# A change to a kernel

A Trainium2 kernel in raw Bass. Each change is traced through the code before it is run; then its result is given, and at the end why.

## The inputs

From the reference program:

~~~python
kernel_name = 'mk_seq_preln_d1_jaxref_r8_1a4e0c'
~~~

The reference program's inputs, by name, type and shape:

~~~text
L0_attn_x: float32 [1, 2048, 128]
L0_attn_W_spin: float32 [128, 128]
L0_attn_b_spin: float32 [128]
L0_attn_W_global: float32 [128, 128]
L0_attn_W_J: float32 [128, 128]
L0_attn_beta: float32 [1]
L0_ffn_w_ln1: float32 [128]
L0_ffn_Wq: float32 [128, 1024]
L0_ffn_Wkva: float32 [128, 48]
L0_ffn_Wkvb: float32 [16, 512]
L0_ffn_Wo: float32 [1024, 128]
L0_ffn_w_ln2: float32 [128]
L0_ffn_Wgate: float32 [128, 8]
L0_ffn_expert_bias: float32 [8]
L0_ffn_Wg: float32 [8, 128, 64]
L0_ffn_Wu: float32 [8, 128, 64]
L0_ffn_Wd: float32 [8, 64, 128]
L0_ffn_sWg: float32 [1, 128, 64]
L0_ffn_sWu: float32 [1, 128, 64]
L0_ffn_sWd: float32 [1, 64, 128]
~~~

## The kernel

This version passes the check below. Parts that the changes do not touch are left out, as marked.

~~~python
from contextlib import ExitStack
import concourse.bass as bass
from concourse import mybir
from concourse.alu_op_type import AluOpType as ALU
F32 = mybir.dt.float32
F32R = mybir.dt.float32r
U32 = mybir.dt.uint32
ACT = mybir.ActivationFunctionType
AX = mybir.AxisListType
P = 128
N = 2048
NB = N // P
GB = 4
NG = NB // GB
BANK = 512
H = 16
HG = 4
LAT = 16
ROPE = 32
NOPE = 32
KD = LAT + ROPE
VW = 32
E = 8
EI = 64
EPS = 1e-5
BIG = 1e30
SCALE_A = 1.0 / float(P) ** 0.5
SCALE_B = 0.125
SLOTS = 8
ST_BANKS = 3
def plan_attention():
    def prepare(i):
        return [("xr", i), ("qp", i, 0), ("qp", i, 1)] + [("tk", i)] + [("tq", i, g) for g in range(4)]
    def maxima(i):
        return [("mx", i, h, c) for h in range(H) for c in range(i // 4 + 1)]
    plan = prepare(0) + prepare(1) + maxima(0) + [("nm", 0)]
    late = []
    slot = 0
    waiting = None
    for i in range(NB):
        quads = [(g, q) for g in range(4) for q in range(i // 4 + 1)]
        count = len(quads)
        early = max(1, (count * 7) // 10)
        prep = prepare(i + 2) if i + 2 < NB else []
        maxi = maxima(i + 1) if i + 1 < NB else []
        for n, (g, q) in enumerate(quads):
            plan.append(("st", i, g, q))
            if waiting:
                plan.append(waiting)
                _, wi, wg, wq = waiting
                if wq == wi // 4:
                    late.append((slot + 1, ("yt", wi, wg)))
                    if wg == 3:
                        late += [(slot + 2, ("yn", wi)), (slot + 3, ("yo", wi))]
            waiting = ("av", i, g, q)
            plan += maxi[min(n, early) * len(maxi) // early:min(n + 1, early) * len(maxi) // early]
            if n + 1 == early and maxi:
                plan.append(("nm", i + 1))
            plan += prep[n * len(prep) // count:(n + 1) * len(prep) // count]
            plan += [s for at, s in late if at == slot]
            late = [x for x in late if x[0] > slot]
            slot += 1
    plan.append(waiting)
    plan += [s for _, s in late]
    plan += [("yt", NB - 1, 3), ("yn", NB - 1), ("yo", NB - 1)]
    return plan
def build(nc, x, w_spin, b_spin, w_global, w_j, beta, w_ln1, w_ln2, w_nope, w_all, w_kv, w_out,
          w_gate, e_bias, w_eg, w_eu, w_ed, w_sd, ident, future, iota, cos, sin, out):
    plan = plan_attention()
    empties = {"xr": "act", "qp": "dve", "tq": "act", "tk": "act", "nm": "act", "yt": "dve", "yn": "act", "yo": "dve"}
    turn, emptied, tally = {}, [], {"act": 0, "dve": 0}
    max_no, tile_no, av_no = {}, {}, {}
    for step in plan:
        if step[0] in empties:
            who = empties[step[0]]
            tally[who] += 1
            turn[step] = len(emptied)
            emptied.append((who, tally[who]))
        elif step[0] == "mx":
            max_no[step] = len(max_no)
        elif step[0] == "st":
            _, i, g, q = step
            for j in range(4 * q, min(4 * q + 4, i + 1)):
                tile_no[i, g, j] = len(tile_no)
        elif step[0] == "av":
            av_no[step] = len(av_no)
    av_of_tile = {}
    for (_, i, g, q), a in av_no.items():
        for j in range(4 * q, min(4 * q + 4, i + 1)):
            av_of_tile[tile_no[i, g, j]] = a
    ctx = ExitStack()
    with ctx:
        def sb(name, shape, dt=F32):
            return ctx.enter_context(nc.sbuf_tensor(name, shape, dt))
        def sem(name):
            return ctx.enter_context(nc.semaphore(name))
        psum = ctx.enter_context(nc.psum_tensor("psum", [P, 8, BANK], F32))
        wsp = sb("wsp", [P, P]); wgl = sb("wgl", [P, P]); wj = sb("wj", [P, P])
        bsp = sb("bsp", [P, 1]); bet = sb("bet", [P, 1]); ln1 = sb("ln1", [P, 1]); ln2 = sb("ln2", [P, 1])
        wnope = sb("wnope", [P, 4, P]); wall = sb("wall", [P, H + 1, KD]); wkv = sb("wkv", [P, 4, LAT])
        wout = sb("wout", [P, 4, P]); wgate = sb("wgate", [P, E]); ebias = sb("ebias", [P, E])
        weg = sb("weg", [P, E + 1, EI]); weu = sb("weu", [P, E + 1, EI])
        wed = sb("wed", [P, E // 2, P]); wsd = sb("wsd", [EI, P])
        idn = sb("idn", [P, P]); fut = sb("fut", [P, P]); iot = sb("iot", [P, E])
        cs = sb("cs", [P, NB, ROPE]); sn = sb("sn", [P, NB, ROPE])
        idr = sb("idr", [P, P], F32R); futr = sb("futr", [P, P], F32R)
        half_neg = sb("half_neg", [P, NB])
        kv_diag = sb("kv_diag", [P, 4, HG * LAT])
        wvo = sb("wvo", [P, 2, P])
        X = sb("X", [P, NB, P]); X1 = X; Y = sb("Y", [P, NB, P]); YR = sb("YR", [P, NB, P])
        stats = sb("stats", [P, NB, 6]); mom = sb("mom", [P, NB, 2]); var_e = sb("var_e", [P, NB]); rstd = sb("rstd", [P, NB])
        xn = YR
        xnT = sb("xnT", [P, N]); sT = sb("sT", [P, N]); s_tok = sb("s_tok", [P, NB, P]); sg = Y
        mean_parts = sb("mean_parts", [P, NG]); mean_sum = sb("mean_sum", [P, 1]); mean_b = sb("mean_b", [P, P]); gi = sb("gi", [P, P])
        eT = sb("eT", [P, 2, BANK])
        region = sb("region", [P, 2 * N + 2 * NB * BANK])
        prob = region[:, 0:2 * N].rearrange("p (a n) -> p a n", a=2)
        probT = region[:, 2 * N:2 * N + 2 * NB * BANK].rearrange("p (a m n) -> p a m n", a=2, m=NB)
        nmax = sb("nmax", [P, NB]); nbias = sb("nbias", [P, NB]); rsum = sb("rsum", [P, NB]); rden = sb("rden", [P, NB])
        oT = sb("oT", [P, BANK]); z = sb("z", [P, BANK]); th = sb("th", [P, BANK])
        stats1 = sb("stats1", [P, NB, 6]); mom1 = sb("mom1", [P, NB, 2])
        ve1 = sb("ve1", [P, NB]); rs1 = sb("rs1", [P, NB]); sq1 = sb("sq1", [P, NB]); ms1 = sb("ms1", [P, NB]); me1 = sb("me1", [P, NB]); rr1 = sb("rr1", [P, NB])
        qT = sb("qT", [P, 3, H * P], F32R)
        kT = sb("kT", [P, 2, N], F32R)
        used = 0
        def take(count):
            nonlocal used
            used += count
            return region[:, used - count:used]
        val = sb("val", [P, NB, VW])
        pb = take(SLOTS * BANK).rearrange("p (s n) -> p s n", s=SLOTS)
        xrT = take(2 * P).rearrange("p (a n) -> p a n", a=2)
        rot1 = take(9 * ROPE).rearrange("p (h d) -> p h d", d=ROPE)
        rot2 = take(9 * ROPE).rearrange("p (h d) -> p h d", d=ROPE)
        qf = take(2 * (H + 1) * KD).rearrange("p (a h d) -> p a h d", a=2, d=KD)
        qs = take(2 * (H + 1) * 2 * KD).rearrange("p (a h c d) -> p a h c d", a=2, c=2, d=KD)
        ks = take(2 * 2 * 2 * KD).rearrange("p (a c r d) -> p a c r d", a=2, c=2, r=2)
        part_max = take(2 * H * 4).rearrange("p (a h c) -> p a h c", a=2, h=H)
        neg_max = take(H)
        acc_s = take(2 * BANK).rearrange("p (a n) -> p a n", a=2)
        ysum = take(H * (LAT + 1)).rearrange("p (h d) -> p h d", h=H)
        yden = take(H)
# ... lines 143 to 165 left out
        comb = take(NB * E).rearrange("p (b e) -> p b e", b=NB)
        tg = take(2 * BANK).rearrange("p (a n) -> p a n", a=2)
        ga = take(2 * BANK).rearrange("p (a n) -> p a n", a=2)
        gu = take(2 * BANK).rearrange("p (a n) -> p a n", a=2)
        hT = take(2 * 5 * BANK).rearrange("p (a k n) -> p a k n", a=2, k=5)
        comb_b = take(NB * E * EI).rearrange("p (b n) -> p b n", b=NB)
        res = take(2 * BANK).rearrange("p (a n) -> p a n", a=2)
        x_in = [sem(f"x_in{t}") for t in range(NG)]; w_in = sem("w_in"); w2_in = sem("w2_in")
        const_set = sem("const_set"); k_one_set = sem("k_one_set"); kv_zero = sem("kv_zero"); kv_placed = sem("kv_placed")
# ... lines 175 to 188 left out
        tile_filled = sem("tile_filled"); tile_exp = sem("tile_exp"); tile_masked = sem("tile_masked"); av_done = sem("av_done")
# ... lines 190 to 207 left out
        def tokens(t):
            return slice(t * BANK, (t + 1) * BANK)
        def group(t):
            return slice(t * GB, (t + 1) * GB)
        def bank4(b):
            return psum[:, b, :].rearrange("p (a c) -> p a c", a=GB)
        def misc(T):
            return psum[:, 6 + T % 2, :]
        def wait_emptied(eng, T):
            who, count = emptied[T]
            eng.wait_ge(act_emptied if who == "act" else dve_emptied, count)
        pairs = E // 2
        ROUTE_STEPS = 13
        @block.sync
        def _(sp):
# ... lines 223 to 229 left out
            for step in plan:
                if step[0] == "nm":
                    i = step[1]
                    wait_emptied(sp, turn[step])
                    sp.dma_start(qT[2 * KD:2 * KD + 1, i % 3, :].bitcast(F32), neg_maxT[:, :].bitcast(F32)).then_inc(max_row_in, 16)
            for t in range(NG):
                sp.wait_ge(res_ready, t + 1)
# ... lines 237 to 240 left out
        def _(pe):
            def transpose(dst, src):
                rows = src.shape[0]
                return nc.tensor.transpose(dst, src, idn[0:rows, 0:rows])
# ... lines 245 to 252 left out
            for t in range(NG):
                pe.wait_ge(xnT_ready, t + 1)
                if t >= 2:
                    pe.wait_ge(s_ready, t - 1)
                nc.tensor.matmul(psum[:, 6 + t % 2, :], wsp[:], xnT[:, tokens(t)], start=True, stop=True).then_inc(s_filled, 1)
            for t in range(NG):
                pe.wait_ge(s_ready, t + 1)
# ... lines 260 to 266 left out
            pe.wait_ge(mean_step, 3)
            nc.tensor.matmul(psum[:, 6, 0:P], mean_b[:], wgl[:], start=True, stop=True).then_inc(gi_filled, 1)
            def energy(t):
                pe.wait_ge(s_ready, NG)
                if t >= 2:
                    pe.wait_ge(z_ready, GB * (t - 1))
                elif t == 1:
                    pe.wait_ge(e_ready, 1)
                nc.tensor.matmul(psum[:, 7, :], wj[:], sT[:, tokens(t)], start=True, stop=True).then_inc(e_filled, 1)
            def probs_transposed(n):
                pe.wait_ge(exp_done, n + 1)
                for k in range(4):
                    if 4 * n + k >= 2:
                        pe.wait_ge(pT_ready, 4 * n + k - 1)
                    for m in range(4):
                        last = transpose(psum[:, 4 + k % 2, m * P:(m + 1) * P], prob[:, n % 2, (4 * k + m) * P:(4 * k + m + 1) * P])
                    last.then_inc(pT_filled, 1)
            def local_field(t, m0, m1):
                pe.wait_ge(pT_ready, 16 * (t + 1))
                if t == 0 and m0 == 0:
                    pe.wait_ge(gi_ready, 1)
                if t >= 1 and m0 == 0:
                    pe.wait_ge(oT_ready, t)
                for m in range(m0, m1):
                    last = nc.tensor.matmul(psum[:, 6, :], s_tok[:, m, :], probT[:, t % 2, m, :], start=(m == 0), stop=(m == NB - 1))
                if m1 == NB:
                    last.then_inc(o_filled, 1)
            def local_field_by_tokens(t):
                pe.wait_ge(oT_ready, t + 1)
                pe.wait_ge(e_ready, min(t + 2, NG))
                if t == NG - 1:
                    pe.wait_ge(z_ready, GB * (NG - 1))
                for u in range(GB):
                    last = transpose(psum[:, 7, u * P:(u + 1) * P], oT[:, u * P:(u + 1) * P])
                last.then_inc(ot_filled, 1)
# ... lines 302 to 304 left out
            for t in range(NG):
                for u in range(GB):
# ... lines 307 to 310 left out
                    for c in range(4):
                        last = nc.tensor.matmul(psum[:, c, :], eT[:, t % 2, u * P:(u + 1) * P], sT[:, tokens(c)], start=True, stop=True)
                    last.then_inc(sc_filled, 1)
                    if n >= 1:
                        probs_transposed(n - 1)
                    if t >= 1 and u >= 1:
                        local_field(t - 1, (0, 0, 5, 10)[u], (0, 5, 10, 16)[u])
                    if t == 0 and u == 2:
                        energy(1)
                    if t >= 1 and u == 3:
                        local_field_by_tokens(t - 1)
                        if t < NG - 1:
# ... lines 323 to 331 left out
            for k in range(4):
                last = nc.tensor.matmul(psum[:, 0, k * 64:(k + 1) * 64], wnope[:, k, :], kv_diag[:, k, :], start=True, stop=True)
            last.then_inc(absorb_filled, 1)
            for k in range(4):
                last = nc.tensor.matmul(psum[64 * (k % 2):64 * (k % 2) + 64, 1, (k // 2) * P:(k // 2 + 1) * P], kv_diag[:, k, :],
                                        wout[:, k, :], start=True, stop=True)
            last.then_inc(absorb_filled, 1)
            pe.wait_ge(absorb_ready, 2)
# ... lines 340 to 342 left out
            for step in plan:
                kind, i = step[0], step[1]
                T = turn.get(step)
                if T is not None and T >= 2:
                    wait_emptied(pe, T - 2)
                if kind == "xr":
                    pe.wait_ge(yr_ready, i + 1)
                    transpose(misc(T)[:, 0:P], YR[:, i, :]).then_inc(filled, 1)
                elif kind == "qp":
                    h0, h1 = ((0, 9), (9, H + 1))[step[2]]
                    wait_emptied(pe, turn["xr", i])
                    nc.tensor.matmul(misc(T)[:, 0:(h1 - h0) * KD], xrT[:, i % 2, :], wall[:, h0:h1, :], start=True, stop=True).then_inc(filled, 1)
                elif kind == "tk":
                    pe.wait_ge(q_split, i + 1)
                    for c in range(2):
                        last = transpose(misc(T)[0:2 * KD, c * P:(c + 1) * P], ks[:, i % 2, c, :, :])
                    last.then_inc(filled, 1)
                elif kind == "tq":
                    g = step[2]
                    for m in range(HG):
                        last = transpose(misc(T)[0:2 * KD, m * P:(m + 1) * P], qs[:, i % 2, HG * g + m, :, :])
                    last.then_inc(filled, 1)
                elif kind == "mx":
                    _, _, h, c = step
                    m = max_no[step]
                    if m >= 2:
                        pe.wait_ge(max_emptied, m - 1)
                    wait_emptied(pe, turn["tq", i, h // HG])
                    k0, k1 = c * BANK, min((c + 1) * BANK, (i + 1) * P)
                    diag = k1 == (i + 1) * P
                    last = nc.tensor.matmul(psum[:, 4 + m % 2, 0:k1 - k0], qT[0:2 * KD, i % 3, h * P:(h + 1) * P],
                                            kT[0:2 * KD, 0, k0:k1], start=True, stop=not diag)
                    if diag:
                        last = nc.tensor.matmul(psum[:, 4 + m % 2, k1 - k0 - P:k1 - k0], idr[:], futr[:], start=False, stop=True)
                    last.then_inc(max_filled, 1)
                elif kind == "nm":
                    pe.wait_ge(neg_max_ready, i + 1)
                    transpose(misc(T)[0:H, 0:P], neg_max[:, :]).then_inc(filled, 1)
                elif kind == "st":
                    _, _, g, q = step
                    if g == 0 and q == 0:
                        pe.wait_ge(max_row_in, 16 * (i + 1))
                    for j in range(4 * q, min(4 * q + 4, i + 1)):
                        n = tile_no[i, g, j]
                        if n >= ST_BANKS:
                            pe.wait_ge(tile_exp, n - ST_BANKS + 1)
                        cols = slice(g * BANK, (g + 1) * BANK)
                        nc.tensor.matmul(psum[:, n % ST_BANKS, :], kT[0:2 * KD + 1, 0, j * P:(j + 1) * P], qT[0:2 * KD + 1, i % 3, cols],
                                         start=True, stop=False)
                        nc.tensor.matmul(psum[:, n % ST_BANKS, :], kT[0:2 * KD, 1, j * P:(j + 1) * P], qT[0:2 * KD, i % 3, cols],
                                         start=False, stop=True).then_inc(tile_filled, 1)
                elif kind == "av":
                    _, _, g, q = step
                    unit = 4 * i + g
                    js = range(4 * q, min(4 * q + 4, i + 1))
                    if q == 0 and unit >= 1:
                        pe.wait_ge(acc_emptied, unit)
                    pe.wait_ge(tile_exp, tile_no[i, g, js[-1]] + 1)
                    if js[-1] == i:
                        pe.wait_ge(tile_masked, unit + 1)
                    for j in js:
                        r = 32 * (j % 4)
                        last = nc.tensor.matmul(psum[r:r + VW, 3, :], val[:, j, :], pb[:, tile_no[i, g, j] % SLOTS, :],
                                                start=(j < 4), stop=(j + 4 > i), skip_group_check=True)
                    last.then_inc(av_done, 1)
                elif kind == "yt":
                    g = step[2]
                    rows = 32 * min(4, i + 1)
                    pe.wait_ge(acc_emptied, 4 * i + g + 1)
                    for m in range(HG):
                        last = transpose(misc(T)[:, m * P:m * P + rows], acc_s[0:rows, g % 2, m * P:(m + 1) * P])
                    last.then_inc(filled, 1)
                elif kind == "yn":
                    pe.wait_ge(ynorm_ready, i + 1)
                    for k in range(2):
                        last = transpose(misc(T)[:, k * P:(k + 1) * P], ynorm[:, 8 * k:8 * k + 8, :])
                    last.then_inc(filled, 1)
                elif kind == "yo":
                    wait_emptied(pe, turn["yn", i])
                    for k in range(2):
                        last = nc.tensor.matmul(misc(T)[:, 0:P], yT[:, k, :], wvo[:, k, :], start=(k == 0), stop=(k == 1))
                    last.then_inc(filled, 1)
            T = len(emptied)
            for t in range(NG):
# ... lines 427 to 434 left out
                last.then_inc(xfT_filled, 1)
            pe.wait_ge(max_emptied, len(max_no))
            pe.wait_ge(tile_exp, len(tile_no))
            for t in range(NG):
                pe.wait_ge(xfT_ready, t + 1)
                for u in range(GB):
                    b = GB * t + u
                    last = nc.tensor.matmul(psum[:, 4, b * E:(b + 1) * E], xfT[:, b * P:(b + 1) * P], wgate[:], start=True, stop=True)
            last.then_inc(lg_filled, 1)
            def up(t, k):
# ... lines 445 to 447 left out
                rows = P if k < pairs else EI
                es = slice(2 * k, 2 * k + 2) if k < pairs else slice(E, E + 1)
                nc.tensor.matmul(psum[0:rows, m % 2, :], weg[:, es, :], xfT[:, tokens(t)], start=True, stop=True).then_inc(g_filled, 1)
                nc.tensor.matmul(psum[0:rows, 2 + m % 2, :], weu[:, es, :], xfT[:, tokens(t)], start=True, stop=True).then_inc(u_filled, 1)
                if k < pairs:
                    pe.wait_ge(comb_ready, t + 1)
# ... lines 454 to 457 left out
            def down(t):
# ... lines 459 to 464 left out
                for u in range(GB):
                    for k in range(5):
                        rows = P if k < pairs else EI
                        last = nc.tensor.matmul(psum[:, 6 + t % 2, u * P:(u + 1) * P], hT[0:rows, t % 2, k, u * P:(u + 1) * P],
                                                wed[:, k, :] if k < pairs else wsd[:], start=(k == 0), stop=(k == 4))
                last.then_inc(d_filled, 1)
            for t in range(NG):
                for k in range(5):
                    up(t, k)
                    if t >= 1 and k == 1:
                        down(t - 1)
            down(NG - 1)
        @block.scalar
        def _(act):
            act.wait_ge(w_in, W1)
            for t in range(NG):
                act.wait_ge(xnT_filled, t + 1)
                nc.scalar.copy(xnT[:, tokens(t)], psum[:, 4 + t % 2, :]).then_inc(xnT_ready, 1)
            for t in range(NG):
                act.wait_ge(s_filled, t + 1)
                nc.scalar.activation(sT[:, tokens(t)], psum[:, 6 + t % 2, :], ACT.Identity, bias=bsp[:],
                                     accum_out=mean_parts[:, t:t + 1]).then_inc(s_ready, 1)
            def energy(t):
                act.wait_ge(e_filled, t + 1)
                nc.scalar.copy(eT[:, t % 2, :], psum[:, 7, :]).then_inc(e_ready, 1)
            def probs_transposed(n):
                t, u = n // GB, n % GB
                if u == 0 and t >= 2:
                    act.wait_ge(o_filled, t - 1)
                for k in range(4):
                    act.wait_ge(pT_filled, 4 * n + k + 1)
                    nc.scalar.copy(probT[:, t % 2, 4 * k:4 * k + 4, u * P:(u + 1) * P], bank4(4 + k % 2)).then_inc(pT_ready, 1)
            def field_tanh(t):
                act.wait_ge(z_ready, GB * (t + 1))
                if t >= 1:
                    act.wait_ge(x1_ready, t)
                nc.scalar.activation(th[:], z[:], ACT.Tanh, scale=bet[:]).then_inc(th_ready, 1)
            energy(0)
            for t in range(NG):
                for u in range(GB):
                    n = GB * t + u
                    if n >= 1:
                        probs_transposed(n - 1)
                    act.wait_ge(bias_ready, n + 1)
                    nc.scalar.activation(prob[:, n % 2, :], psum[:, 0:4, :], ACT.Exp, bias=nbias[:, n:n + 1], scale=SCALE_A,
                                         accum_out=rsum[:, n:n + 1]).then_inc(exp_done, 1)
                    if t == 0 and u == 2:
                        energy(1)
                    if t >= 1 and u == 3:
                        field_tanh(t - 1)
                        if t < NG - 1:
                            energy(t + 1)
            probs_transposed(NB - 1)
            field_tanh(NG - 1)
            act.wait_ge(absorb_filled, 1)
            nc.scalar.copy(wall[:, 0:H, 0:LAT], psum[:, 0, 0:H * LAT].rearrange("p (h r) -> p h r", h=H)).then_inc(absorb_ready, 1)
            act.wait_ge(absorb_filled, 2)
            nc.scalar.copy(wvo[:], psum[:, 1, 0:2 * P].rearrange("p (k c) -> p k c", k=2)).then_inc(absorb_ready, 1)
            act.wait_ge(w2_in, W2)
            for step in plan:
                kind, i = step[0], step[1]
                T = turn.get(step)
                if T is not None and emptied[T][0] == "act":
                    act.wait_ge(filled, T + 1)
                if kind == "xr":
                    nc.scalar.activation(xrT[:, i % 2, :], misc(T)[:, 0:P], ACT.Copy, scale=ln1[:]).then_inc(act_emptied, 1)
                elif kind == "tk":
                    nc.scalar.copy(kT[0:2 * KD, 0, i * P:(i + 1) * P], misc(T)[0:2 * KD, 0:P])
                    nc.scalar.copy(kT[0:2 * KD, 1, i * P:(i + 1) * P], misc(T)[0:2 * KD, P:2 * P]).then_inc(act_emptied, 1)
                elif kind == "tq":
                    g = step[2]
                    nc.scalar.copy(qT[0:2 * KD, i % 3, g * BANK:(g + 1) * BANK], misc(T)[0:2 * KD, :]).then_inc(act_emptied, 1)
                elif kind == "nm":
                    if i >= 1:
                        act.wait_ge(max_row_in, 16 * i)
                    nc.scalar.copy(neg_maxT[:, :], misc(T)[0:H, 0:P]).then_inc(act_emptied, 1)
                elif kind == "st":
                    _, _, g, q = step
                    for j in range(4 * q, min(4 * q + 4, i + 1)):
                        n = tile_no[i, g, j]
                        act.wait_ge(tile_filled, n + 1)
                        if n >= SLOTS:
                            act.wait_ge(av_done, av_of_tile[n - SLOTS] + 1)
                        nc.scalar.activation(pb[:, n % SLOTS, :], psum[:, n % ST_BANKS, :], ACT.Exp, scale=SCALE_B).then_inc(tile_exp, 1)
                elif kind == "av":
                    _, _, g, q = step
                    if q == i // 4:
                        unit = 4 * i + g
                        rows = 32 * min(4, i + 1)
                        act.wait_ge(av_done, av_no[step] + 1)
                        if unit >= 2:
                            act.wait_ge(filled, turn["yt", (unit - 2) // 4, (unit - 2) % 4] + 1)
                        nc.scalar.copy(acc_s[0:rows, g % 2, :], psum[0:rows, 3, :]).then_inc(acc_emptied, 1)
                elif kind == "yn":
                    nc.scalar.copy(yT[:], misc(T)[:, 0:2 * P].rearrange("p (k c) -> p k c", k=2)).then_inc(act_emptied, 1)
            for t in range(NG):
                act.wait_ge(xfT_filled, t + 1)
                nc.scalar.activation(xfT[:, tokens(t)], psum[:, 6 + t % 2, :], ACT.Copy, scale=ln2[:]).then_inc(xfT_ready, 1)
            act.wait_ge(route, 3)
            nc.scalar.activation(pe_, lshift, ACT.Exp).then_inc(lexp_ready, 1)
            for t in range(NG):
                for k in range(5):
                    m = 5 * t + k
                    rows = P if k < pairs else EI
                    act.wait_ge(g_filled, m + 1)
                    if m >= 2:
                        act.wait_ge(ga_done, m - 1)
                    nc.scalar.activation(tg[0:rows, m % 2, :], psum[0:rows, m % 2, :], ACT.Tanh, scale=0.5).then_inc(tanh_done, 1)
        @block.vector
        def _(dve):
            nc.vector.memset(kT[2 * KD:2 * KD + 1, 0, :].bitcast(F32), 1.0).then_inc(k_one_set, 1)
            for b in range(NB):
                if b % GB == 0:
                    dve.wait_ge(x_in[b // GB], 16)
                nc.vector.bn_stats(stats[:, b, :], X[:, b, :]).then_inc(x_stats, 1)
            for b in range(NB):
                dve.wait_ge(x_stats, b + 1)
# ... lines 582 to 590 left out
            dve.wait_ge(mean_step, 1)
            nc.vector.tensor_scalar(mean_sum[:], mean_sum[:], 1.0 / N, None, ALU.mult).then_inc(mean_step, 1)
            dve.wait_ge(mean_step, 2)
            nc.vector.tensor_copy(mean_b[:], mean_sum[:].to_broadcast([P, P])).then_inc(mean_step, 1)
# ... lines 595 to 603 left out
            nc.vector.tensor_copy(futr[:], fut[:]).then_inc(masks_r, 1)
            nc.vector.tensor_scalar(wed[:], wed[:], 0.5, None, ALU.mult).then_inc(sd_half, 1)
            nc.vector.tensor_scalar(wsd[:], wsd[:], 0.5, None, ALU.mult).then_inc(sd_half, 1)
            def field(t):
                dve.wait_ge(o_filled, t + 1)
# ... lines 609 to 622 left out
            def norm1(t):
                dve.wait_ge(x1_ready, t + 1)
                for b in range(GB * t, GB * t + GB):
                    nc.vector.bn_stats(stats1[:, b, :], X1[:, b, :]).then_inc(y_stats, 1)
                for b in range(GB * t, GB * t + GB):
                    dve.wait_ge(y_stats, b + 1)
                    nc.vector.bn_aggr(mom1[:, b, :], stats1[:, b, :]).then_inc(y_mom, 1)
                dve.wait_ge(y_pool, 5 * t + 2)
                dve.wait_ge(y_mom, GB * (t + 1))
                for b in range(GB * t, GB * t + GB):
                    nc.vector.tensor_scalar(Y[:, b, :], X1[:, b, :], mom1[:, b, 0:1], rs1[:, b:b + 1], ALU.subtract, ALU.mult).then_inc(y_ready, 1)
            for n in range(NB):
                t, u = n // GB, n % GB
                dve.wait_ge(sc_filled, n + 1)
                nc.vector.tensor_reduce(nmax[:, n:n + 1], psum[:, 0:4, :], AX.XY, ALU.max, negate=True).then_inc(max_found, 1)
                dve.wait_ge(max_found, n + 1)
                nc.vector.tensor_scalar(nbias[:, n:n + 1], nmax[:, n:n + 1], SCALE_A, None, ALU.mult).then_inc(bias_ready, 1)
                if t >= 1 and u == 3:
                    field(t - 1)
                if t >= 2 and u == 1:
                    norm1(t - 2)
            norm1(NG - 2)
# ... lines 645 to 647 left out
            for step in plan:
                kind, i = step[0], step[1]
                T = turn.get(step)
                if kind == "qp":
# ... lines 652 to 662 left out
                    if 2 * i + half >= 1:
                        dve.wait_ge(qf_ready, 2 * i + half)
                    nc.vector.tensor_tensor(rot1[:, 0:k, :], src[:, :, LAT:KD], cos_b, ALU.mult).then_inc(rotated, 1)
                    nc.vector.tensor_tensor(rot2[:, 0:k, 0:ROPE // 2], hi, sin_lo, ALU.mult).then_inc(rotated, 1)
                    nc.vector.tensor_tensor(rot2[:, 0:k, ROPE // 2:ROPE], lo, sin_hi, ALU.mult).then_inc(rotated, 1)
                    nc.vector.tensor_copy(qf[:, i % 2, h0:h1, 0:LAT], src[:, :, 0:LAT]).then_inc(dve_emptied, 1)
                    rot += 3
                    dve.wait_ge(rotated, rot)
                    nc.vector.tensor_tensor(qf[:, i % 2, h0:h1, LAT:KD], rot1[:, 0:k, :], rot2[:, 0:k, :], ALU.add).then_inc(qf_ready, 1)
                elif kind == "mx":
                    _, _, h, c = step
# ... lines 674 to 676 left out
                    if i >= 2:
                        dve.wait_ge(neg_max_ready, i - 1)
                    nc.vector.tensor_reduce(part_max[:, i % 2, h, c:c + 1], psum[:, 4 + m % 2, 0:w], AX.X, ALU.max).then_inc(max_emptied, 1)
                elif kind == "nm":
                    dve.wait_ge(max_emptied, max_no["mx", i, H - 1, i // 4] + 1)
                    if i >= 1:
                        dve.wait_ge(filled, turn["nm", i - 1] + 1)
                    nc.vector.tensor_reduce(neg_max[:, :], part_max[:, i % 2, :, 0:i // 4 + 1], AX.X, ALU.max, negate=True).then_inc(neg_max_ready, 1)
                elif kind == "yt":
                    g = step[2]
# ... lines 687 to 692 left out
                elif kind == "yn":
                    wait_emptied(dve, turn["yt", i, 3])
                    nc.vector.reciprocal(yden, ysum[:, :, LAT]).then_inc(yden_ready, 1)
                    dve.wait_ge(yden_ready, i + 1)
                    if i >= 1:
                        dve.wait_ge(filled, turn["yn", i - 1] + 1)
                    nc.vector.tensor_tensor(ynorm, ysum[:, :, 0:LAT], yden.unsqueeze(2).to_broadcast([P, H, LAT]), ALU.mult).then_inc(ynorm_ready, 1)
                elif kind == "yo":
# ... lines 701 to 707 left out
            def then(ins):
                nonlocal steps
                steps += 1
                ins.then_inc(route, 1)
                dve.wait_ge(route, steps)
            dve.wait_ge(lg_filled, 1)
            then(nc.vector.tensor_tensor(logit, psum[:, 4, 0:NB * E].rearrange("p (b e) -> p b e", b=NB),
                                         ebias[:].unsqueeze(1).to_broadcast([P, NB, E]), ALU.add))
            then(nc.vector.tensor_reduce(lmax, logit, AX.X, ALU.max))
            then(nc.vector.tensor_tensor(lshift, logit, lmax.unsqueeze(2).to_broadcast([P, NB, E]), ALU.subtract))
            dve.wait_ge(lexp_ready, 1)
            for b in range(NB):
                last = nc.vector.max(top[:, b, :], pe_[:, b, :])
            then(last)
            for b in range(NB):
# ... lines 723 to 734 left out
            def finish(t):
                dve.wait_ge(d_filled, t + 1)
                dve.wait_ge(x1h_ready, 1)
                if t >= 2:
                    dve.wait_ge(out_done[t - 2], 16)
                nc.vector.tensor_tensor(res[:, t % 2, :].rearrange("p (b c) -> p b c", b=GB), bank4(6 + t % 2), x1h[:, group(t), :],
                                        ALU.add).then_inc(res_ready, 1)
            for t in range(NG):
                for k in range(5):
# ... lines 744 to 749 left out
                    dve.wait_ge(u_filled, m + 1)
                    if t >= 2 and k == 0:
                        dve.wait_ge(d_filled, t - 1)
                    if k < pairs:
# ... lines 754 to 757 left out
                    else:
                        nc.vector.tensor_tensor(hT[0:rows, t % 2, k, :], ga[0:rows, m % 2, :], psum[0:rows, 2 + m % 2, :], ALU.mult).then_inc(hT_ready, 1)
                    if t >= 1 and k == 2:
                        finish(t - 1)
            finish(NG - 1)
        @block.gpsimd
        def _(pool):
# ... lines 765 to 769 left out
            pool.wait_ge(x_mom, NB)
            nc.gpsimd.tensor_scalar(var_e[:], mom[:, :, 1], EPS, None, ALU.add).then_inc(x_var, 1)
            pool.wait_ge(x_var, 1)
            nc.gpsimd.tensor_tensor(rstd[:], var_e[:], half_neg[:], ALU.pow).then_inc(x_rstd, 1)
# ... lines 774 to 776 left out
            for t in range(NG):
# ... lines 778 to 780 left out
                pool.wait_ge(y_mom, GB * (t + 1))
                nc.gpsimd.tensor_scalar(ve1[:, g], mom1[:, g, 1], EPS, None, ALU.add).then_inc(y_pool, 1)
                pool.wait_ge(y_pool, 5 * t + 1)
                nc.gpsimd.tensor_tensor(rs1[:, g], ve1[:, g], half_neg[:, 0:GB], ALU.pow).then_inc(y_pool, 1)
                pool.wait_ge(y_pool, 5 * t + 2)
                nc.gpsimd.tensor_tensor(sq1[:, g], rs1[:, g], rs1[:, g], ALU.mult).then_inc(y_pool, 1)
                pool.wait_ge(y_pool, 5 * t + 3)
                nc.gpsimd.tensor_tensor(ms1[:, g], sq1[:, g], mom1[:, g, 1], ALU.mult).then_inc(y_pool, 1)
                pool.wait_ge(y_pool, 5 * t + 4)
                nc.gpsimd.tensor_scalar(me1[:, g], ms1[:, g], EPS, None, ALU.add).then_inc(y_pool, 1)
                pool.wait_ge(y_pool, 5 * t + 5)
                nc.gpsimd.tensor_tensor(rr1[:, g], me1[:, g], half_neg[:, 0:GB], ALU.pow).then_inc(x_rstd, 1)
                pool.wait_ge(x_rstd, t + 2)
                pool.wait_ge(y_ready, GB * (t + 1))
                for b in range(GB * t, GB * t + GB):
                    nc.gpsimd.tensor_scalar(YR[:, b, :], Y[:, b, :], rr1[:, b:b + 1], None, ALU.mult).then_inc(yr_ready, 1)
            highs = 0
            for step in plan:
                kind, i = step[0], step[1]
                if kind == "qp" and step[2] == 1:
                    a = i % 2
                    pool.wait_ge(qf_ready, 2 * (i + 1))
                    if i >= 2:
                        pool.wait_ge(filled, turn["tq", i - 2, 3] + 1)
                    high = qs[:, a, :, 0, :]
                    nc.gpsimd.tensor_copy(high.bitcast(F32R), qf[:, a, :, :]).then_inc(q_high, 1)
                    pool.wait_ge(q_high, 2 * i + 1)
                    nc.gpsimd.tensor_tensor(qs[:, a, :, 1, :].bitcast(F32R), qf[:, a, :, :], high, ALU.subtract).then_inc(q_high, 1)
                    nc.gpsimd.tensor_copy(val[:, i, 0:LAT], qf[:, a, H, 0:LAT])
                    pool.wait_ge(q_high, 2 * i + 2)
                    for r in range(2):
                        last = nc.gpsimd.tensor_copy(ks[:, a, :, r, :], qs[:, a, H, :, :])
                    last.then_inc(q_split, 1)
                elif kind == "st" and step[3] == i // 4:
                    g = step[2]
                    n = tile_no[i, g, i]
                    pool.wait_ge(tile_exp, n + 1)
                    tile = pb[:, n % SLOTS, :].rearrange("p (h q) -> p h q", h=HG)
                    nc.gpsimd.affine_select(out=tile, in_=tile, compare_op=ALU.is_ge, fill=0.0, base=0,
                                            pattern=[[0, HG], [1, P]], channel_multiplier=-1).then_inc(tile_masked, 1)
            pool.wait_ge(h_mom, NB)
            nc.gpsimd.tensor_tensor(ms2[:], mom2[:, :, 0], mom2[:, :, 0], ALU.mult).then_inc(h_pool, 1)
            pool.wait_ge(h_pool, 1)
            nc.gpsimd.tensor_tensor(ms2[:], ms2[:], mom2[:, :, 1], ALU.add).then_inc(h_pool, 1)
            pool.wait_ge(h_pool, 2)
            nc.gpsimd.tensor_scalar(ms2[:], ms2[:], EPS, None, ALU.add).then_inc(h_pool, 1)
            pool.wait_ge(h_pool, 3)
            nc.gpsimd.tensor_tensor(r2[:], ms2[:], half_neg[:], ALU.pow).then_inc(h_pool, 1)
            pool.wait_ge(h_pool, 4)
            for b in range(NB):
                nc.gpsimd.tensor_scalar(xn2[:, b, :], hid[:, b, :], r2[:, b:b + 1], None, ALU.mult).then_inc(xn2_ready, 1)
            nc.gpsimd.tensor_tensor(x1h[:], X1[:], hid, ALU.add).then_inc(x1h_ready, 1)
            pool.wait_ge(route, ROUTE_STEPS)
            for t in range(NG):
                wide = comb_b[:, group(t), :].rearrange("p b (e i) -> p (b e) i", e=E)
                narrow = comb[:, group(t), :].rearrange("p b e -> p (b e)").unsqueeze(2).to_broadcast([P, GB * E, EI])
                nc.gpsimd.tensor_copy(wide, narrow).then_inc(comb_ready, 1)
_OUT = [((1, 2048, 128), "float32")]
def kernel(**inputs):
    import numpy as _np
    import concourse.bacc as _bacc
    from concourse import mybir as _mybir
    from concourse.bass_utils import run_bass_kernel_spmd as _run
    a = {k: _np.asarray(v) for k, v in inputs.items()}
    wq = a["L0_ffn_Wq"].reshape(P, H, 64)
    wkva = a["L0_ffn_Wkva"]
    pairs_first = _np.concatenate([_np.arange(0, ROPE, 2), _np.arange(1, ROPE, 2)])
    w_all = _np.zeros((P, H + 1, KD), _np.float32)
    w_all[:, :H, LAT:] = wq[:, :, NOPE + pairs_first]
    w_all[:, H, :LAT] = wkva[:, :LAT]
    w_all[:, H, LAT:] = wkva[:, LAT + pairs_first]
    by_quarter = lambda w: w.reshape(4, P, -1).transpose(1, 0, 2)
    w_nope = by_quarter(wq[:, :, :NOPE].transpose(1, 2, 0).reshape(H * NOPE, P))
    w_kv = by_quarter(a["L0_ffn_Wkvb"].T)
    w_out = by_quarter(a["L0_ffn_Wo"].reshape(H, 64, P)[:, :NOPE].reshape(H * NOPE, P))
# ... lines 856 to 874 left out
    }
    nc = _bacc.Bacc("TRN2", target_bir_lowering=False, num_devices=1)
    maps, args = {}, []
    for name, v in arrays.items():
        v = _np.ascontiguousarray(v)
        maps[f"in_{name}"] = v
        args.append(nc.dram_tensor(f"in_{name}", v.shape, _mybir.dt.from_np(v.dtype), kind="ExternalInput").ap())
    args.append(nc.dram_tensor("out_0", (N, P), _mybir.dt.float32, kind="ExternalOutput").ap())
    build(nc, *args)
    r = _run(nc, [maps], core_ids=[0])
    return r.results[0]["out_0"].reshape(_OUT[0][0])
~~~

## The check

Each version is built for the chip and then run in the instruction-level simulator with its race detector on. The run must end, and the outputs must be finite and agree with the reference within bounds. A version can fail by a data race, a semaphore race, a deadlock, NaN or inf, wrong values, a read of memory that it has not written, or a refusal by the build. The simulator fills memory that was never written with NaN and refuses most reads of bytes that still belong to an earlier tile.

## Change 1, to the kernel above

~~~diff
--- before.py
+++ after.py
@@ -27,6 +27,9 @@
 SCALE_A = 1.0 / float(P) ** 0.5
 SCALE_B = 0.125
 SLOTS = 8
+AV_LAG = 3
+Y_LAG = 3
+NM_LEAD = 6
 ST_BANKS = 3
 def plan_attention():
     def prepare(i):
@@ -36,34 +39,29 @@
     plan = prepare(0) + prepare(1) + maxima(0) + [("nm", 0)]
     late = []
     slot = 0
-    waiting = None
     for i in range(NB):
-        quads = [(g, q) for g in range(4) for q in range(i // 4 + 1)]
-        count = len(quads)
-        early = max(1, (count * 7) // 10)
+        tiles = [(g, j) for g in range(4) for j in range(i + 1)]
+        count = len(tiles)
+        early = max(1, min(count - NM_LEAD, count * 9 // 10))
         prep = prepare(i + 2) if i + 2 < NB else []
         maxi = maxima(i + 1) if i + 1 < NB else []
-        for n, (g, q) in enumerate(quads):
-            plan.append(("st", i, g, q))
-            if waiting:
-                plan.append(waiting)
-                _, wi, wg, wq = waiting
-                if wq == wi // 4:
-                    late.append((slot + 1, ("yt", wi, wg)))
-                    if wg == 3:
-                        late += [(slot + 2, ("yn", wi)), (slot + 3, ("yo", wi))]
-            waiting = ("av", i, g, q)
+        for n, (g, j) in enumerate(tiles):
+            plan.append(("st", i, g, j))
+            if j % 4 == 3 or j == i:
+                late.append((slot + AV_LAG, ("av", i, g, j // 4)))
+                if j == i:
+                    late.append((slot + AV_LAG + Y_LAG, ("yt", i, g)))
+                    if g == 3:
+                        late += [(slot + AV_LAG + 2 * Y_LAG, ("yn", i)), (slot + AV_LAG + 3 * Y_LAG, ("yo", i))]
+            due = [step for at, step in late if at <= slot]
+            late = [x for x in late if x[0] > slot]
+            plan += due
             plan += maxi[min(n, early) * len(maxi) // early:min(n + 1, early) * len(maxi) // early]
             if n + 1 == early and maxi:
                 plan.append(("nm", i + 1))
             plan += prep[n * len(prep) // count:(n + 1) * len(prep) // count]
-            plan += [s for at, s in late if at == slot]
-            late = [x for x in late if x[0] > slot]
             slot += 1
-    plan.append(waiting)
-    plan += [s for _, s in late]
-    plan += [("yt", NB - 1, 3), ("yn", NB - 1), ("yo", NB - 1)]
-    return plan
+    return plan + [step for _, step in late]
 def build(nc, x, w_spin, b_spin, w_global, w_j, beta, w_ln1, w_ln2, w_nope, w_all, w_kv, w_out,
           w_gate, e_bias, w_eg, w_eu, w_ed, w_sd, ident, future, iota, cos, sin, out):
     plan = plan_attention()
@@ -79,9 +77,7 @@
         elif step[0] == "mx":
             max_no[step] = len(max_no)
         elif step[0] == "st":
-            _, i, g, q = step
-            for j in range(4 * q, min(4 * q + 4, i + 1)):
-                tile_no[i, g, j] = len(tile_no)
+            tile_no[step[1:]] = len(tile_no)
         elif step[0] == "av":
             av_no[step] = len(av_no)
     av_of_tile = {}
@@ -379,18 +375,17 @@
                     pe.wait_ge(neg_max_ready, i + 1)
                     transpose(misc(T)[0:H, 0:P], neg_max[:, :]).then_inc(filled, 1)
                 elif kind == "st":
-                    _, _, g, q = step
-                    if g == 0 and q == 0:
+                    _, _, g, j = step
+                    n = tile_no[i, g, j]
+                    if g == 0 and j == 0:
                         pe.wait_ge(max_row_in, 16 * (i + 1))
-                    for j in range(4 * q, min(4 * q + 4, i + 1)):
-                        n = tile_no[i, g, j]
-                        if n >= ST_BANKS:
-                            pe.wait_ge(tile_exp, n - ST_BANKS + 1)
-                        cols = slice(g * BANK, (g + 1) * BANK)
-                        nc.tensor.matmul(psum[:, n % ST_BANKS, :], kT[0:2 * KD + 1, 0, j * P:(j + 1) * P], qT[0:2 * KD + 1, i % 3, cols],
-                                         start=True, stop=False)
-                        nc.tensor.matmul(psum[:, n % ST_BANKS, :], kT[0:2 * KD, 1, j * P:(j + 1) * P], qT[0:2 * KD, i % 3, cols],
-                                         start=False, stop=True).then_inc(tile_filled, 1)
+                    if n >= ST_BANKS:
+                        pe.wait_ge(tile_exp, n - ST_BANKS + 1)
+                    cols = slice(g * BANK, (g + 1) * BANK)
+                    nc.tensor.matmul(psum[:, n % ST_BANKS, :], kT[0:2 * KD + 1, 0, j * P:(j + 1) * P], qT[0:2 * KD + 1, i % 3, cols],
+                                     start=True, stop=False)
+                    nc.tensor.matmul(psum[:, n % ST_BANKS, :], kT[0:2 * KD, 1, j * P:(j + 1) * P], qT[0:2 * KD, i % 3, cols],
+                                     start=False, stop=True).then_inc(tile_filled, 1)
                 elif kind == "av":
                     _, _, g, q = step
                     unit = 4 * i + g
@@ -539,13 +534,11 @@
                         act.wait_ge(max_row_in, 16 * i)
                     nc.scalar.copy(neg_maxT[:, :], misc(T)[0:H, 0:P]).then_inc(act_emptied, 1)
                 elif kind == "st":
-                    _, _, g, q = step
-                    for j in range(4 * q, min(4 * q + 4, i + 1)):
-                        n = tile_no[i, g, j]
-                        act.wait_ge(tile_filled, n + 1)
-                        if n >= SLOTS:
-                            act.wait_ge(av_done, av_of_tile[n - SLOTS] + 1)
-                        nc.scalar.activation(pb[:, n % SLOTS, :], psum[:, n % ST_BANKS, :], ACT.Exp, scale=SCALE_B).then_inc(tile_exp, 1)
+                    n = tile_no[step[1:]]
+                    act.wait_ge(tile_filled, n + 1)
+                    if n >= SLOTS:
+                        act.wait_ge(av_done, av_of_tile[n - SLOTS] + 1)
+                    nc.scalar.activation(pb[:, n % SLOTS, :], psum[:, n % ST_BANKS, :], ACT.Exp, scale=SCALE_B).then_inc(tile_exp, 1)
                 elif kind == "av":
                     _, _, g, q = step
                     if q == i // 4:
@@ -811,7 +804,7 @@
                     for r in range(2):
                         last = nc.gpsimd.tensor_copy(ks[:, a, :, r, :], qs[:, a, H, :, :])
                     last.then_inc(q_split, 1)
-                elif kind == "st" and step[3] == i // 4:
+                elif kind == "st" and step[3] == i:
                     g = step[2]
                     n = tile_no[i, g, i]
                     pool.wait_ge(tile_exp, n + 1)
~~~

### Trace

1. The hunks, in order.
- Constants: `AV_LAG = 3`, `Y_LAG = 3`, `NM_LEAD = 6`.
- `plan_attention`: one `st` step per tile (i, g, j) instead of per quad. `av` falls due 3 slots after the quad's last tile, `yt` at +6, `yn` at +9, `yo` at +12. `nm` and `prep` are spread over the new count. This shifts `turn`, the `misc` banks 6/7, and the order on PE, ACT, DVE and Pool.
- `tile_no[step[1:]]`: numbering per step.
- PE `st`: loop removed; same waits, banks `n % 3`.
- ACT `st`: loop removed; same waits, `pb` slot `n % 8`.
- Pool mask: the trigger becomes `step[3] == i`.
No buffer, shape, operand or engine changes, so space and legality are untouched. No wait is removed.

2. Numbering. `tile_no` still runs over i, g, j in order, and slot equals n. Block i starts at slot S(i) = 2i(i+1): 0, 4, 12, 24, 40. The mask fires once per (i, g) in order, so `tile_masked >= unit + 1` still counts correctly. `early` is 1, 2, 6, 10 for i = 0..3, always within count, so `nm` is emitted after all of `maxi`.

3. The plan by hand, with due steps placed directly after `st`.
- i=0: av(0,g) at slots 3,4,5,6; yt(0,g) at 6,7,8,9; yn0 at 12; yo0 at 15.
- i=1: diagonal tiles at 5,7,9,11; av at 8,10,12,14; yt at 11,13,15,17; yn1 at 20; yo1 at 23.
- i=2: diagonal tiles at 14,17,20,23; av at 17,20,23,26; yt at 20,23,26,29.
Within a slot the order is the order of appending to `late`. Slot 6: yt(0,0), av(0,3). Slot 8: yt(0,2), av(1,0). Slot 12: yn0, av(1,2).

4. Can the `av`/`yt` waits form a cycle over `acc_s[g % 2]`? ACT at `av` runs `act.wait_ge(filled, turn["yt", unit-2] + 1)` before its copy. Unit 2 is av(0,2) at slot 5, and it needs yt(0,0), due at slot 6. The waiting step now comes before the step it waits on. The `yt` is on PE, so the question is whether PE can reach it.

5. PE between av(0,2) and yt(0,0).
- Slot 5: st n=5, av(0,2), then maxima of block 2 (second half, `early` = 2), ("nm", 2), and prep(3)[1:2] = qp(3,0). Prep has 8 steps over 8 tiles, one per slot.
- Slot 6: st n=6, then yt(0,0), then av(0,3).
ACT executes in plan order. It does the exp of n=5, then stops at av(0,2) until `filled >= turn[yt(0,0)] + 1`. Every later ACT step is held, beginning with the copy for nm2.

6. What does PE need from ACT on that stretch?
- st n=6 needs `tile_exp >= 6 - 3 + 1 = 4`. ACT has given 6 before it stops. Met. `max_row_in` is needed only at g=0, j=0.
- The mx(2,h,0) steps in slot 5 need `wait_emptied(turn["tq", 2, h // 4])`. Prep(2) was spread over slots 0..3, so those ACT copies precede av(0,2). `max_emptied` comes from DVE. Met.
- The turn waits `wait_emptied(pe, T - 2)`: these need the turn sequence.

7. Turn sequence around slots 3 to 6. Slot 3 ends with tq(2,2), tq(2,3). Slot 4 gives xr3. Slot 5 gives nm2, qp(3,0). Slot 6 gives yt(0,0), then prep[2:3] = qp(3,1). Let T = turn[yt(0,0)]. Then T-1 = qp(3,0), T-2 = nm2, T-3 = xr3.
- PE nm2 waits for T-4 = tq(2,3), emptied by ACT in slot 3. Met.
- PE qp(3,0) waits for xr3, emptied by ACT in slot 4. Met.
- PE yt(0,0) waits `wait_emptied(pe, T - 2)`, which is nm2. `empties["nm"] = "act"`, so this is `act_emptied` counting the copy `nc.scalar.copy(neg_maxT[:, :], misc(T)[0:H, 0:P]).then_inc(act_emptied, 1)`.

8. Check of the position of nm2. For i=1, tiles are (0,0),(0,1),(1,0),..., count = 8. `early = max(1, min(8 - 6, 72 // 10)) = max(1, min(2, 7)) = 2`. `n + 1 == early` holds at local n=1, slot 4+1 = 5. The code does `plan += due` before the maxima and before `plan.append(("nm", i + 1))`. av(0,2) was appended at slot 2 with time 2+3 = 5, so it is due in slot 5. The order in the plan is av(0,2), mx..., nm2, qp(3,0), st(1,1,0), yt(0,0). Prep in slot 5 is `prep[1*8//8 : 2*8//8]` = element 1 = ("qp", 3, 0); `prepare` has 3+1+4 = 8 elements. Step 7 stands.

9. Does the ACT branch apply to av(0,2)? q = 0 and `i // 4` = 0, so `q == i // 4` holds. unit = 4*0+2 = 2, so `unit >= 2` holds, and the key is ("yt", 0, 0). The wait value is T+1. `filled` is incremented only by PE, once per turn step, and T+1 needs the increment on the last transpose of yt(0,0) itself.

10. The cycle.
- ACT sits at `act.wait_ge(filled, T + 1)` in av(0,2).
- PE sits at `wait_emptied(pe, T - 2)` before yt(0,0), with `filled` at T.
- The `act_emptied` count for nm2 needs ACT's nm2 copy, which follows av(0,2) in ACT's program.
`act_emptied` has no other incrementer than ACT in the printed lines. The Trainium skill, "Trainium Architecture — The Big Picture", states that each engine runs its own instruction stream and synchronizes only through semaphores, so a wait in that stream holds what is behind it. The cycle is fixed by program order and occurs on every schedule.

11. Is anything met before slot 5's stall? 
- `pb`: tiles 0..5 use slots 0..5, with no reuse until n=8.
- Bank 3: av(0,1) waits `acc_emptied >= 1`, av(0,2) waits `acc_emptied >= 2`; ACT's copies for units 0 and 1 have no `yt` wait. Ordered.
- Score banks: guarded by `tile_exp >= n - 2`; n=6 reuses bank 0 after exp of n=3.
- `max_row_in`: the DMA for nm1 follows ACT's nm1 copy, which waited `max_row_in >= 16`, so two such DMAs are never in flight together. st(1,0,0) waits for 32.
- `qT[i % 3]`: tq(2) writes slot 2; tq(3) into slot 0 is never reached.
- `xrT[1]` rewritten by xr3: PE's qp(1,*) precede the xr3 transpose, and ACT waits on `filled` for that transpose.
- Parts of DVE's `qp`, `mx` and `yt` are left out; DVE runs qp(3,0) after nm2 and stops at yt(0,0).

12. Later places, briefly. `ysum` reuse: yt(1,0) at slot 11 precedes yn0 at slot 12 in DVE order, so head group 0 of block 0 would be overwritten before yn0 reads it, unless the omitted `yt` lines guard it. This lies past the stall. The `pb` reuse distance is at most 3+3 = 6 slots, under 8, so that wait forms no cycle.

13. Forecast. The ACT and PE cycle over yt(0,0), nm2 and av(0,2) is certain and rests on printed lines. No race was found before it, and the `ysum` ordering fault is not reached. The run is expected to hang early in the attention phase.

Verdict before the run: it deadlocks (chance of passing: 2 in 100).

### Result

The version deadlocked.

~~~text
DeadlockException: Deadlock detected!
simulate(): machine quiescent with 7 timeline(s) still parked — deadlock:
  Core 0: PE waits for ACT, ACT waits for PE.
  Core 0: PE is stuck at I-1079 (EventSemaphore, just before kernel.py:240): act_emptied (Sem150) is 21 and must be >= 22. ACT I-7031 (TensorCopy, kernel.py:535) would add 1, but comes 2 instructions after I-7028, where ACT is stuck; 106 more instructions would add to it.
  Core 0: ACT is stuck at I-7028 (TensorCopy, kernel.py:550): filled (Sem149) is 29 and must be >= 30. PE I-1083 (Matmult, kernel.py:240) would add 1, but comes 4 instructions after I-1079, where PE is stuck; 210 more instructions would add to it.
  Core 0: PL is stuck at I-12368 (EventSemaphore, just before kernel.py:799): qf_ready (Sem153) is 7 and must be >= 8. DVE I-9621 (TensorTensor, kernel.py:664) would add 1, but comes 6 instructions after I-9612, where DVE is stuck; 24 more instructions would add to it.
  Core 0: SP is stuck at I-83 (DMACopy, kernel.py:230): act_emptied (Sem150) is 21 and must be >= 22. ACT I-7031 (TensorCopy, kernel.py:535) would add 1, but comes 2 instructions after I-7028, where ACT is stuck; 106 more instructions would add to it.
  Core 0: DVE is stuck at I-9612 (TensorReduce, kernel.py:685): filled (Sem149) is 29 and must be >= 30. PE I-1083 (Matmult, kernel.py:240) would add 1, but comes 4 instructions after I-1079, where PE is stuck; 210 more instructions would add to it.
~~~

## Trying a fix

Step 10 found it: PE's `act_emptied` 21, needing 22, is the nm2 copy; ACT's `filled` 29, needing 30, is yt(0,0), turn 29. `Y_LAG = 3` set it off. A repair through `Y_LAG` must place yt(0,g) before av(0,g+2) and, for step 12, yn0 before yt(1,0): at most 2.

~~~diff
--- before.py
+++ after.py
@@ -29,5 +29,5 @@
 SLOTS = 8
 AV_LAG = 3
-Y_LAG = 3
+Y_LAG = 2
 NM_LEAD = 6
 ST_BANKS = 3
~~~

In block 0, yt(0,0) and av(0,2) both fall due in slot 5, and yt was appended to `late` first. In slot 10, yn0 likewise precedes yt(1,0), so `ysum` is read before it is replaced. Later blocks leave wider gaps. The `pb` distance stays at most 6, under 8. Every printed wait then looks to an earlier plan step. The left-out DVE lines for qp, yt and yo remain the risk. Chance of passing: 90 in 100.

The patched version passed the check.

The passing run confirms that `Y_LAG = 2` removes the cycle; the patched version was not run on a chip. It cures the fault and gives up one slot of `yt` lag, two of `yn` and three of `yo`, in every block. "Every printed wait" is too wide: `act.wait_ge(filled, T + 1)` looks to its own step. The `ysum` claim rests on left-out `yt` lines. A deeper `acc_s` rotation could also break the cycle.

## Why change 1 failed

The rule comes from the code: the `yt` of unit−2 must stand in the plan before the `av` whose ACT copy waits on it, or PE must reach that `yt` without needing, directly or through another engine, that ACT copy or anything behind it in ACT's program. The passing kernel's plan emitted `yt` one slot after its `av`, ahead of the `av` two units on.

A chip would hang too (not run): the Trainium skill, "Debugging Trainium Hangs", names unsatisfiable semaphore waits as a cause of hangs.

The trace in hindsight. Steps 4 and 10 decided it, and both hold.

Step 11's stopping point for DVE rested on left-out lines; the DVE and PL lines of the message agree with it. Step 12's `ysum` overwrite also rested on left-out `yt` lines. It was not run, since the stall came first, and in the patched version yn0 stands before yt(1,0), both in slot 10.

To carry over. When a change adds fixed lags to a plan that all engines walk in order, lay out the slots of the shortest block and of the start of the block after it, and check that no wait looks to a step that stands later in the plan than its own. Where one does, follow every wait of the producing engine up to that later step, rotation waits such as `T - 2` included.
